# A change to a kernel

A Trainium2 kernel in raw Bass. Each change is traced through the code before it is run; then its result is given, and at the end why.

## The inputs

From the reference program:

~~~python
kernel_name = 'mk_lm_tower_d1_tok_ids256_r4_664faf'
~~~

The reference program's inputs, by name, type and shape:

~~~text
x: int32 [2, 2048]
L0_tok_emb_2: float32 [125000, 64]
L0_tok_emb_3: float32 [125000, 64]
L0_tok_emb_4: float32 [125000, 64]
L0_attn_Wk1: float32 [64, 64]
L0_attn_bk1: float32 [64]
L0_attn_Wk2: float32 [64, 64]
L0_attn_bk2: float32 [64]
L0_attn_Wq1: float32 [64, 64]
L0_attn_bq1: float32 [64]
L0_attn_Wq2: float32 [64, 64]
L0_attn_bq2: float32 [64]
L0_attn_Wv: float32 [64, 64]
L0_attn_bv: float32 [64]
L0_attn_ln_w: float32 [64]
L0_attn_ln_b: float32 [64]
L0_attn_Wo: float32 [64, 64]
L0_attn_bo: float32 [64]
L0_ffn_w1s: float32 [255, 64]
L0_ffn_b1s: float32 [255]
L0_ffn_w2s: float32 [255, 64, 64]
L0_ffn_b2s: float32 [255, 64]
~~~

## The kernel

This version passes the check below. Parts that the changes do not touch are left out, as marked.

~~~python
from contextlib import ExitStack
import concourse.bass as bass
from concourse import mybir
F32 = mybir.dt.float32
BF16 = mybir.dt.bfloat16
I32 = mybir.dt.int32
ALU = mybir.AluOpType
ACT = mybir.ActivationFunctionType
AXX = mybir.AxisListType.X
P = 128
B, T, D = 2, 2048, 64
K = 64
VOCAB = 125000
PRIME = 31
EPS = 1e-5
NT = B * T // P
TB = T // P
GT = 4
HP = GT // 2
NG = NT // GT
GN = GT * P
HN = HP * P
PAR = 64
NW = 9
GW = 32
TOKEN = 2 * D
PW = 2 * D + 2
CH = 4
NB = 3
S = P // 2
ND = PAR // 2
UNIT = 8
FU = PAR // UNIT
SU = 3
NU = FU + SU + 1
OVP = 72
OVD = OVP // 2
SLOTS = PAR * NT * P
OV0 = PAR * S
FAR = 1 << 16
BEYOND = 1 << 20
TWO_PI = 6.283185
ROUND = 12582912.0
GUESS = 1585597824.0
W01, W23, W45, W7, W6 = 0, 2, 10, 42, 106
NBLK = 170
CLS = 5 * D + GW
COLUMNS = [("ID", P), ("MASK", P), ("IOTA", P), ("FREQ", 1), ("OFF", 1), ("ANGLE", 1), ("ROUND", 1), ("EPS", NG // B * 3 * GT), ("W1", P), ("W2", P),
           ("WV", D), ("WO", D), ("HH", P), ("TREE", P), ("CLASS", P), ("B1", 1), ("B2K", 1), ("B2Q", 1), ("BNODE", 1),
           ("LNW", 1), ("LNB", 1), ("BV", D), ("BO", D), ("MEANROW", P), ("TURN", 1), ("KEEP", 1), ("LEAST", 1), ("LATER1", 1), ("LATER2", 1),
           ("SEL", 5 * P), ("TOKEN", NT), ("RANK", OVP)]
C = {}
C_ALL = 0
# ... lines 54 to 56 left out
def summed(g):
    return GT - (g * GT + GT) // TB + g * GT // TB
class Chain:
    def __init__(self, eng, sem):
        self.eng, self.sem, self.n = eng, sem, 0
    def put(self, ins):
        self.n += 1
        ins.then_inc(self.sem, 1)
    def settle(self):
        self.eng.wait_ge(self.sem, self.n)
def build(nc, x, emb2, emb3, emb4, small, nodes, paths, turns, out):
    with ExitStack() as ctx:
        def sb(name, shape, dt=F32):
            return ctx.enter_context(nc.sbuf_tensor(name, shape, dt))
        def psum(name, shape):
            return ctx.enter_context(nc.psum_tensor(name, shape, F32))
        def sem(name):
            return ctx.enter_context(nc.semaphore(name))
        def sems(names):
            return [sem(n) for n in names.split()]
        xq0 = psum("xq0", [P, 512])
        hs0 = psum("hs0", [P, 512])
# ... lines 79 to 82 left out
        cw = sb("cw", [P, C_ALL])
        def const(name, rows=P, n=None):
            return cw[0:rows, C[name]:C[name] + (n or dict(COLUMNS)[name])]
        ident, mask, iota = const("ID"), const("MASK"), const("IOTA")
# ... lines 87 to 116 left out
        xov = sb("xov", [P, OVD, PW])
        pay = xov[:, 0:NT, :]
        ph, pu, pr = (scratch[:, n * 2 * GN:(n + 1) * 2 * GN].rearrange("p (a s) -> p a s", a=2) for n in range(3))
        feat = sb("feat", [P, 2, 2, GN])
        kft, pt = (late[:, n * GN:(n + 1) * GN].rearrange("p (t f) -> p t f", t=GT) for n in (1, 2))
        st = late[:, 3 * GN:4 * GN].rearrange("p (t d) -> p t d", t=2 * GT)
        bits = sb("bits", [P, HN], BF16)
        h2 = pay[:, :, D:TOKEN]
        one = sb("one", [P, NT, PAR], BF16)
        lsum = sb("lsum", [P, PAR], BF16)
        lpart = sb("lpart", [P, PAR], BF16)
        row0 = sb("row0", [P, GT])
        idx1 = sb("idx1", [P, NT], I32)
        wf = sb("wf", [P, NBLK, D])
        path = sb("path", [D + 1, PAR, GW])
        xs = pages[:, 0:ND * PW].rearrange("p (a w) -> p a w", w=PW)
        spare = pages[:, ND * PW:]
        xo = spare[:, 0:4 * PW].rearrange("p (n w) -> p n w", n=4)
        yo = spare[:, 4 * PW:4 * PW + 4 * D].rearrange("p (n d) -> p n d", n=4)
        yTs = spare[:, 1024:1024 + 2 * P]
        vq = sb("vq", [P, OVD])
        wov = sb("wov", [P, SU, UNIT, CLS])
        wlast = att[:].rearrange("p (m d) -> p m d", m=UNIT)
        plast = sb("plast", [D + 1, 2, UNIT, GW])
        x1 = feat[:].rearrange("p a b s -> p (a b s)")[:, 0:NB * 4 * P].rearrange("p (b t s) -> p b t s", b=NB, t=4)
        xb = sb("xb", [P, NB, 4, P])
# ... lines 143 to 147 left out
        zT = scratch[:].rearrange("p (b c s) -> p b c s", b=2, c=5)
        roi = sb("roi", [P, ND], I32)
        rot = sb("rot", [P, CH])
        iov = sb("iov", [P, OVD], I32)
        io4 = sb("io4", [P, 4], I32)
        onesf = sb("onesf", [P, PAR])
        cnt, oca, ocb, oce, occ, exc, cu, cv = (sb(n, [PAR, 1]) for n in ("cnt", "oca", "ocb", "oce", "occ", "exc", "cu", "cv"))
        ge1, page1 = (sb(n, [PAR, OVP]) for n in ("ge1", "page1"))
        ub, vb = (sb(n, [PAR, P]) for n in ("ub", "vb"))
        rowf = sb("rowf", [P, OVD])
        valid = sb("valid", [P, OVD])
        ovx = sb("ovx", [P, OVD], I32)
        ovq = sb("ovq", [P, 4], I32)
        pgi = sb("pgi", [1, OVP + 2], I32)
        slots = nc.dram_tensor("slots", (SLOTS, PW), F32, kind="Internal").ap()
        s_ids, s_ident, s_small, s_wf, s_slot0, s_path = sems("s_ids s_ident s_small s_wf s_slot0 s_path")
        s_xs = [sem(f"s_xs{c}") for c in range(ND // CH)]
        g_clear, dv = sems("g_clear dv")
        d_ids, p_ids, d_idx, d_fold, p_fold, d_wvt, p_wp, d_ready = sems("d_ids p_ids d_idx d_fold p_fold d_wvt p_wp d_ready")
        g_emb = [sem(f"g_emb{g}") for g in range(NG)]
        g_scat = [sem(f"g_scat{g}") for g in range(NG)]
        d_ln1, d_phase, d_mask, d_state, d_keep, d_h2, d_xf = sems("d_ln1 d_phase d_mask d_state d_keep d_h2 d_xf")
        d_bits, d_one, d_rank, d_slot, d_count = sems("d_bits d_one d_rank d_slot d_count")
        p_xT, p_q, p_hid, p_sc, p_phk, p_phq, p_inc, p_y, p_wp2 = sems("p_xT p_q p_hid p_sc p_phk p_phq p_inc p_y p_wp2")
        p_kft, p_hT, p_node, p_mis, p_rank = sems("p_kft p_hT p_node p_mis p_rank")
        a_xp, a_xT, a_hid, a_tk, a_tq, a_turn, a_sin, a_kft, a_yT, a_fT, a_pay = sems(
            "a_xp a_xT a_hid a_tk a_tq a_turn a_sin a_kft a_yT a_fT a_pay")
        p_cnt, d_ovc, p_ovi, d_cmp, p_pg, d_pg, d_ovx = sems("p_cnt d_ovc p_ovi d_cmp p_pg d_pg d_ovx")
        g_ovs, g_ovq, g_load, g_xov, g_all, d_xo, d_vq, d_iov = sems("g_ovs g_ovq g_load g_xov g_all d_xo d_vq d_iov")
        s_wov = [sem(f"s_wov{n}") for n in range(SU)]
        s_plast, s_ploop, s_wlast, s_step = sems("s_plast s_ploop s_wlast s_step")
        p_x, a_xb, a_x, p_lg, a_lg, a_act, d_g, a_g16, d_gr, a_gr16, d_gT = sems("p_x a_xb a_x p_lg a_lg a_act d_g a_g16 d_gr a_gr16 d_gT")
        p_g, d_z, p_mm, a_y, p_y2, d_y = sems("p_g d_z p_mm a_y p_y2 d_y")
        d_yo, g_out, g_ov, g_turn, g_step = sems("d_yo g_out g_ov g_turn g_step")
        def bc_mid(ap, shape):
            return ap.unsqueeze(1).to_broadcast(shape)
        def tile(t):
            return slice(t * P, (t + 1) * P)
        def columns(n, count=1):
            return slice(n * S, (n + count) * S)
        def double_rows(u, n):
            return xs[:, 4 * u + n, :] if u < FU else xov[:, 4 * (u - FU) + n, :] if u < NU - 1 else xo[:, n, :]
        def page_path(u, m, looped):
            return path[:, UNIT * u + m, :] if u < FU else wov[0:D + 1, u - FU, m, 5 * D:] if u < NU - 1 else plast[:, looped, m, :]
        def page_weights(u, m, c):
            return (wov[:, u - FU] if u < NU - 1 else wlast)[:, m, c * D:(c + 1) * D]
        def tiles(g):
            return slice(g * GT, (g + 1) * GT)
        def half(h):
            return slice(h * D, (h + 1) * D)
        ids = x.rearrange("b t -> (b t)")
        xps, qps = xq0[:, 0:HN], xq0[:, HN:2 * HN]
# ... lines 200 to 207 left out
        backps = mr[:, 0:4 * D].rearrange("p (j h d) -> p j h d", j=2, h=2)
        ovps = sc[:].rearrange("p a b -> p (a b)")
        rows_out = out.rearrange("b t d -> (b t) d")
        block = ctx.enter_context(nc.Block())
        @block.sync
        def _(sp):
            rows = ids.rearrange("(n p) -> n p", p=P)
            sp.dma_start(xi[0:NT, 3:3 + P], rows).then_inc(s_ids, 16)
            sp.dma_start(cw[:, P:C_ALL], small[:, P:C_ALL]).then_inc(s_small, 16)
            flat = slots[0:OV0].rearrange("(q a) d -> q (a d)", q=P)
            quarter = (NBLK + 3) // 4
            width, zero = OV0 // P * PW, wf[:].rearrange("p b d -> p (b d)")[:, NBLK * D - OV0 // P * PW // 2:]
            sp.wait_ge(g_clear, 1)
            for n in range(2):
                w = width // 2
                sp.wait_ge(g_emb[n], 16 * 3 * GT)
                sp.dma_start(flat[:, n * w:(n + 1) * w], zero[:, 0:w]).then_inc(s_slot0, 16)
            for n in range(4):
                b0, b1 = n * quarter, min(NBLK, (n + 1) * quarter)
                sp.wait_ge(g_emb[n + 2], 16 * 3 * GT)
                if n == 2:
                    sp.wait_ge(s_slot0, 32)
                sp.dma_start(wf[:, b0:b1, :].rearrange("p b d -> p (b d)"), nodes[:, b0 * D:b1 * D]).then_inc(s_wf, 16)
            sp.wait_ge(g_emb[6], 16 * 3 * GT)
            sp.dma_start(path[:].rearrange("p a w -> p (a w)"), paths).then_inc(s_path, 16)
            for g in range(NG):
                sp.wait_ge(g_scat[g], 16 * GT)
            first = slots[0:OV0].rearrange("(q a) d -> q a d", q=S)
            for c in range(ND // CH):
                for h in range(2):
                    sp.dma_start(xs[h * S:(h + 1) * S, c * CH:(c + 1) * CH, :],
                                 first[:, h * ND + c * CH:h * ND + (c + 1) * CH, :]).then_inc(s_xs[c], 16)
            sp.wait_ge(d_pg, 1)
            nt = sp.value_load(pgi[0:1, OVP + 1:OVP + 2], min_val=1, max_val=OVD // 4 - SU - 1)
            def classes(first):
                return [sp.value_load(pgi[0:1, bass.ds(first + m, 1)], min_val=0, max_val=PAR - 1) for m in range(UNIT)]
            def weights(c):
                return turns[bass.ds(c * P, P), 0:5 * D]
            def columns_of(c):
                return turns[bass.ds(c * P, D + 1), 5 * D:CLS]
            for u in range(SU):
                for m, c in enumerate(classes(u * UNIT)):
                    sp.dma_start(wov[:, u, m, :], turns[bass.ds(c * P, P), :]).then_inc(s_wov[u], 16)
            last = classes(SU * UNIT)
            for m, c in enumerate(last):
                sp.dma_start(plast[:, 0, m, :], columns_of(c)).then_inc(s_plast, 16)
            for m, c in enumerate(last):
                sp.dma_start(wlast[:, m, :], weights(c)).then_inc(s_wlast, 16)
            with sp.Fori(0, nt) as j:
                later = classes(j * UNIT + (SU + 1) * UNIT)
                sp.wait_ge(p_lg, j + NU)
                sp.sem_inc(s_step, 1)
                for m, c in enumerate(later):
                    sp.dma_start(plast[:, 1, m, :], columns_of(c)).then_inc(s_ploop, 16)
                sp.wait_ge(p_mm, j + NU)
                sp.sem_inc(s_step, 1)
                for m, c in enumerate(later):
                    sp.dma_start(wlast[:, m, :], weights(c)).then_inc(s_wlast, 16)
        @block.gpsimd
        def _(pool):
            pool.memset(wf[:].rearrange("p b d -> p (b d)")[:, NBLK * D - OV0 // P * PW // 2:], 0.0).then_inc(g_clear, 1)
            pool.memset(pay[:, :, TOKEN:PW], 0.0).then_inc(g_clear, 1)
            pool.memset(xov[:, NT:OVD, :], 0.0)
            def gather(g):
                for t in range(g * GT, (g + 1) * GT):
                    for j, table in enumerate((emb2, emb3, emb4)):
                        pool.indirect_dma_start(emb[:, t, j, :], None, table,
                                                bass.IndirectOffsetOnAxis(idx[:, j, t:t + 1], 0)).then_inc(g_emb[g], 16)
            def scatter(g):
                pool.wait_ge(d_slot, g + 1)
                pool.wait_ge(a_pay, g + 1)
                for t in range(g * GT, (g + 1) * GT):
                    pool.indirect_dma_start(slots, bass.IndirectOffsetOnAxis(idx1[:, t:t + 1], 0), pay[:, t, :], None,
                                            bounds_check=SLOTS - 1, oob_is_err=False).then_inc(g_scat[g], 16)
            pool.wait_ge(d_idx, 1)
            for g in range(NG):
                gather(g)
            pool.wait_ge(s_slot0, 32)
            for g in range(NG):
                scatter(g)
            pool.wait_ge(d_ovx, 1)
            for g in range(NG):
                pool.wait_ge(g_scat[g], 16 * GT)
            pool.sem_inc(g_turn, 1)
            for n in range(4 * SU):
                pool.indirect_dma_start(xov[:, n, :].bitcast(I32), None, slots.bitcast(I32), bass.IndirectOffsetOnAxis(ovx[:, n:n + 1], 0),
                                        bounds_check=SLOTS - 1, oob_is_err=False).then_inc(g_ovs, 16)
            pool.wait_ge(d_pg, 1)
            nt = pool.value_load(pgi[0:1, OVP + 1:OVP + 2], min_val=1, max_val=OVD // 4 - SU - 1)
            with pool.Fori(0, nt) as j:
                pool.tensor_copy(ovq[:], ovx[:, bass.ds(j * 4 + 4 * SU, 4)]).then_inc(g_ovq, 1)
                pool.wait_ge(g_ovq, j + 1)
                pool.sem_inc(g_step, 1)
                for n in range(4):
                    pool.indirect_dma_start(xo[:, n, :].bitcast(I32), None, slots.bitcast(I32), bass.IndirectOffsetOnAxis(ovq[:, n:n + 1], 0),
                                            bounds_check=SLOTS - 1, oob_is_err=False).then_inc(g_load, 16)
                pool.wait_ge(g_load, j * 64 + 64)
                pool.tensor_copy(xov[:, bass.ds(j * 4 + 4 * SU, 4), :], xo[:]).then_inc(g_xov, 1)
                pool.wait_ge(g_xov, j + 1)
            pool.sem_inc(g_all, 1)
            def scatter_out(index, rows):
                return pool.indirect_dma_start(rows_out, bass.IndirectOffsetOnAxis(index, 0), rows, None,
                                               bounds_check=B * T - 1, oob_is_err=False)
            for n in range(ND):
                if n % 4 == 0:
                    pool.wait_ge(d_y, n // 4 + 1)
                scatter_out(roi[:, n:n + 1], xs[:, n, D:TOKEN]).then_inc(g_out, 16)
            pool.wait_ge(d_iov, 1)
            for n in range(4 * SU):
                if n % 4 == 0:
                    pool.wait_ge(d_y, FU + n // 4 + 1)
                scatter_out(iov[:, n:n + 1], xov[:, n, D:TOKEN]).then_inc(g_out, 16)
            with pool.Fori(0, nt) as j:
                pool.wait_ge(d_yo, j + 1)
                pool.sem_inc(g_step, 1)
                for n in range(4):
                    scatter_out(io4[:, n:n + 1], yo[:, n, :]).then_inc(g_ov, 16)
                pool.wait_ge(g_ov, j * 64 + 64)
                pool.sem_inc(g_turn, 1)
            pool.wait_ge(g_out, 16 * (ND + 4 * SU))
        @block.scalar
        def _(act):
            act.dma_start(xi[1:NT, 0:3], ids.rearrange("(n p) -> n p", p=P)[0:NT - 1, P - 3:P]).then_inc(s_ids, 16)
            act.dma_start(cw[:, 0:P], small[:, 0:P]).then_inc(s_ident, 16)
            act.wait_ge(s_small, 16)
            def centre(g):
                act.wait_ge(d_ln1, g + 1)
                if g >= 2:
                    act.wait_ge(p_y, g - 1)
                for t in range(GT):
                    ins = act.activation(xp[:, g % 2, t, :], tsum[:, g % 2, t, :], ACT.Identity, bias=nbias[:, t:t + 1], scale=ry[:, t:t + 1])
                ins.then_inc(a_xp, 1)
            def turn_x(g):
                act.wait_ge(p_xT, g + 1)
                act.copy(xT[:, g % 2, :], xps).then_inc(a_xT, 1)
            def hidden(g):
                act.wait_ge(p_hid, g + 1)
                act.activation(hid[:].rearrange("q (a h s) -> q h a s", h=2, s=P), mm[:, :, 0:HN].rearrange("q h (a s) -> q h a s", s=P),
                               ACT.Gelu, bias=const("B1")).then_inc(a_hid, 1)
            def phases(g):
                act.wait_ge(p_phq, g + 1)
                act.activation(ph[:, 1, :], mm[:, 0, :], ACT.Tanh, bias=const("B2Q")).then_inc(a_tq, 1)
                act.wait_ge(p_phk, g + 1)
                act.activation(ph[:, 0, :], mm[:, 1, :], ACT.Tanh, bias=const("B2K")).then_inc(a_tk, 1)
                act.wait_ge(a_tk, g + 1)
                act.wait_ge(a_tq, g + 1)
                act.activation(pu[:].bitcast(I32), ph[:], ACT.Identity, bias=const("OFF"), scale=const("FREQ")).then_inc(a_turn, 1)
            def features(g):
                act.wait_ge(d_phase, g + 1)
                if g >= 2:
                    act.wait_ge(p_y, g - 1)
                act.activation(feat[:, g % 2], pr[:], ACT.Sin, bias=const("ANGLE"), scale=TWO_PI).then_inc(a_sin, 1)
            def turn_k(g):
                act.wait_ge(p_kft, g + 1)
                if g:
                    act.wait_ge(p_inc, g)
                act.copy(kft[:], mm[:, 1, :].rearrange("p (t f) -> p t f", t=GT)).then_inc(a_kft, 1)
            def turn_y(g):
                act.wait_ge(p_y, g + 1)
                if g:
                    act.wait_ge(p_wp2, g)
                act.copy(yT[:], yps).then_inc(a_yT, 1)
            def turn_f(g):
                act.wait_ge(p_hT, g + 1)
                if g:
                    act.wait_ge(p_node, g)
                act.copy(fT[:], hps).then_inc(a_fT, 1)
            def payload(g):
                act.wait_ge(d_xf, g + 1)
                act.wait_ge(g_clear, 2)
                act.copy(pay[:, tiles(g), 0:D], xfin[:]).then_inc(a_pay, 1)
            for k in range(NG + 3):
# ... lines 380 to 394 left out
            def turn_pages(u, j=0):
                act.wait_ge(p_x, j + (u + 1))
                if u >= NB:
                    act.wait_ge(d_z, j * 4 + 4 * (u - NB + 1))
                    act.wait_ge(p_lg, j + (u - NB + 1))
                xT4 = (tp1 if u == 1 else tp)[0:D, :].rearrange("p (a b) -> p a b", a=4)
                act.copy(xb[0:D, u % NB], xT4).then_inc(a_xb, 1)
                return xT4
            def left_half(u, xT4):
                act.copy(x1[0:D, u % NB], xT4)
            def right_half(u, xT4):
                act.copy(x1[D:P, u % NB], xT4).then_inc(a_x, 1)
            def both_halves(u, xT4):
                left_half(u, xT4)
                right_half(u, xT4)
            def gates(u, j=0):
                lg = lgps1 if u == 1 else lgps
                act.wait_ge(p_lg, j + (u + 1))
                if u:
                    act.wait_ge(d_g, j + u)
                act.activation(la[:], lg[:, 0:P], ACT.Abs)
                act.activation(s6[:], lg[:, P:2 * P], ACT.Identity, bias=const("KEEP"), scale=const("TURN")).then_inc(a_lg, 1)
                act.wait_ge(a_lg, j + (u + 1))
                act.activation(ge[:], la[:], ACT.Gelu).then_inc(a_act, 1)
            def split(u, j=0):
                act.wait_ge(d_g, j + (u + 1))
                act.copy(g16[:], g32[:]).then_inc(a_g16, 1)
            def split_rest(u, j=0):
                act.wait_ge(d_gr, j + (u + 1))
                if u:
                    act.wait_ge(d_gT, j + u)
                act.copy(gr16[:], gr32[:]).then_inc(a_gr16, 1)
            def results(u, j=0):
                act.wait_ge(p_mm, j + (u + 1))
                if u:
                    act.wait_ge(p_y2, j + u)
                act.copy(yTs[:], zps).then_inc(a_y, 1)
# ... lines 432 to 462 left out
        def _(pe):
# ... lines 464 to 491 left out
            def ranks(g):
# ... lines 493 to 500 left out
                if g:
                    pe.matmul(rankps, ones64[:], bc_mid(lsum[:], [P, GT, PAR]), start=False, stop=False)
                pe.matmul(rankps, onesb[0:1, :], iotab[:].rearrange("p t c -> p (t c)"), start=False, stop=True).then_inc(p_rank, 1)
            def turn_x(g):
                pe.wait_ge(a_xp, g + 1)
                if g:
                    pe.wait_ge(a_xT, g)
                    pe.wait_ge(d_keep, g)
                for p in range(HP):
                    last = pe.transpose(xps[:, tile(p)], xp[:, g % 2, 2 * p:2 * p + 2, :].rearrange("q t d -> q (t d)"), ident)
                last.then_inc(p_xT, 1)
# ... lines 512 to 531 left out
            def base(g):
                for p in range(HP):
                    last = pe.matmul(qps[:, tile(p)], xT[:, g % 2, tile(p)], wqd[:], start=True, stop=True)
                last.then_inc(p_q, 1)
            def turn_h(g):
                pe.wait_ge(d_xf, g + 1)
                if g:
                    pe.wait_ge(a_fT, g)
                    pe.wait_ge(d_bits, g)
                for p in range(HP):
                    last = pe.transpose(hps[:, tile(p)], xfin[:, 2 * p:2 * p + 2, :].rearrange("q t d -> q (t d)"), ident)
                last.then_inc(p_hT, 1)
# ... lines 544 to 554 left out
            def phases(g):
                pe.wait_ge(a_hid, g + 1)
                pe.matmul(mm[:, 0, :], cw[D:P, C["W2"]:C["W2"] + P], hid[D:P, :], start=True, stop=True).then_inc(p_phq, 1)
                pe.matmul(mm[:, 1, :], const("W2", D), hid[0:D, :], start=True, stop=True).then_inc(p_phk, 1)
            def node_scores(g):
                pe.wait_ge(a_fT, g + 1)
                pe.matmul(nodeps, const("TREE"), fT[:], start=True, stop=True).then_inc(p_node, 1)
            def project(g):
                pe.wait_ge(a_yT, g + 1)
                if g:
                    pe.wait_ge(d_h2, g)
                for p in range(HP):
                    last = pe.matmul(yp[:, 1, p * 2 * P:(p + 1) * 2 * P], yT[:, tile(p)], wpd[:], start=True, stop=True)
                last.then_inc(p_wp2, 1)
            def classes(g):
                pe.wait_ge(d_bits, g + 1)
                if g:
                    pe.wait_ge(d_rank, g)
                for p in range(HP):
                    last = pe.matmul(misps[:, tile(p)], bits[:, tile(p)], claw[:], start=True, stop=True)
                last.then_inc(p_mis, 1)
            def keep_busy(count, bank=mm[:, 0, :]):
                for _ in range(count):
                    pe.matmul(bank, tri64[:], sel[:, 0, 0:4, :].rearrange("p c s -> p (c s)"), start=True, stop=True)
# ... lines 579 to 601 left out
            pe.wait_ge(d_count, NG)
            pe.matmul(sc[0:PAR, 1, 0:1], lsum[:], onesb[:, 0:1], start=True, stop=True).then_inc(p_cnt, 1)
            keep_busy(3)
            pe.wait_ge(d_ovc, 1)
            pe.matmul(sc[0:PAR, 1, 1:2], cw[0:PAR, C["MASK"]:C["MASK"] + PAR], oce[:], start=True, stop=True).then_inc(p_ovi, 1)
            keep_busy(6)
            pe.wait_ge(d_cmp, 1)
            pe.matmul(ovps[0:1, 3 * P + OVP:3 * P + OVP + 1], onesf[0:PAR, 0:1], oce[:], start=True, stop=True)
            pe.matmul(ovps[0:1, 3 * P:3 * P + OVP], cw[0:PAR, C["TOKEN"]:C["TOKEN"] + 1], page1[:], start=True, stop=True)
            pe.matmul(ovps[:, 2 * P:2 * P + OVP], ub[:], page1[:], start=True, stop=True)
            pe.matmul(ovps[:, 0:OVP], vb[:], page1[:], start=True, stop=True).then_inc(p_pg, 1)
            def turn_pages(u, j=0):
                if u >= 2:
                    pe.wait_ge(a_x, j + u)
                if u < FU:
                    pe.wait_ge(s_xs[4 * u // CH], 32)
                elif u < NU - 1:
                    pe.wait_ge(g_ovs, 64 * SU)
                else:
                    pe.wait_ge(d_xo, j + 1)
                    pe.matmul(tp[:, 0:D], ones64[:], tri64[:, 0:D], start=True, stop=True)
                for n in range(4):
                    last = pe.transpose((tp1 if u == 1 else tp)[0:D, tile(n)], double_rows(u, n)[:, 0:D], ident)
                last.then_inc(p_x, 1)
            def node_logits(u, j=0, looped=0):
                lg = lgps1 if u == 1 else lgps
                pe.wait_ge(a_xb, j + (u + 1))
                if u >= 2:
                    pe.wait_ge(a_lg, j + u)
                if FU <= u < NU - 1:
                    pe.wait_ge(s_wov[u - FU], 16 * UNIT)
                elif looped:
                    pe.wait_ge(s_ploop, j * (16 * UNIT))
                elif u == NU - 1:
                    pe.wait_ge(s_plast, 16 * UNIT)
                for s in range(2):
                    for n in range(4):
                        rows = slice(n * GW, (n + 1) * GW)
                        pe.matmul(lg[rows, columns(s)], page_path(u, 2 * n + s, looped), xb[0:D + 1, u % NB, n, columns(s)],
                                  start=True, stop=True, tile_position=(0, n * GW))
                for s in range(2):
                    for n in range(4):
                        rows = slice(n * GW, (n + 1) * GW)
                        last = pe.matmul(lg[rows, columns(2 + s)], page_path(u, 2 * n + s, looped)[:, NW - 1:NW].to_broadcast([D + 1, GW]),
                                         xb[0:D + 1, u % NB, n, columns(s)], start=True, stop=True, tile_position=(0, n * GW))
                last.then_inc(p_lg, 1)
            def spread(u, n, j=0):
                pe.wait_ge(d_gT, j + (u + 1))
                if 4 * u + n > 1:
                    pe.wait_ge(d_z, j * 4 + (4 * u + n - 1))
                for c in range(5):
                    last = pe.matmul(gps[n % 2][:, tile(c)], sel[:, n, c, :], gT[:, u % NB, :], start=True, stop=True)
                last.then_inc(p_g, 1)
            def node_products(u, part, j=0):
# ... lines 656 to 659 left out
                z, last = zT[:, u % 2], None
                def product(h, c, weights, first, count, stop):
                    rows = P if c < 4 else D + NW
                    return pe.matmul(zps[half(h), columns(first - 4 * h, count)], weights[0:rows], z[0:rows, c, columns(first, count)],
                                     start=(c == 0), stop=stop)
# ... lines 665 to 675 left out
                else:
                    if u == NU - 1:
                        pe.wait_ge(s_wlast, j * (16 * UNIT) + 16 * UNIT)
                    for c in range(5):
                        for h in range(2):
# ... lines 681 to 693 left out
            pe.wait_ge(s_path, 16)
            pe.wait_ge(d_pg, 1)
            for u in range(2):
                turn_pages(u)
# ... lines 698 to 717 left out
            with pe.Fori(0, nt) as j:
# ... lines 719 to 724 left out
                for n in range(4):
                    spread(u, n, j + 1)
                pe.wait_ge(s_wlast, j * (16 * UNIT) + 2 * 16 * UNIT)
                pe.matmul(tp[:, 0:D], ones64[:], tri64[:, 0:D], start=True, stop=True)
        @block.vector
        def _(dve):
# ... lines 731 to 764 left out
            settle()
            dve.tensor_scalar(lnb64[:], lnb64[:], 1.0 / D, None, ALU.mult).then_inc(d_fold, 1)
            put(dve.tensor_copy(hcat[:, 0:D], const("HH", D, D)))
            put(dve.tensor_tensor(rtmp[:].rearrange("p a b -> p (a b)")[:, 0:P], mask, ident, ALU.subtract))
# ... lines 769 to 787 left out
            put(dve.tensor_copy(wpd[D:P, P:2 * P], yp[D:P, 1, 0:P]))
            dve.wait_ge(g_clear, 2)
            put(dve.tensor_copy(pay[:, :, TOKEN], const("TOKEN")))
            settle()
            dve.wait_ge(d_wvt, 1)
            dve.sem_inc(d_ready, 1)
            def embed(g):
                t0, par = g * GT, g % 2
                dve.wait_ge(g_emb[g], 16 * 3 * GT)
                if g >= 2:
                    dve.wait_ge(a_xp, g - 1)
# ... lines 799 to 805 left out
            def reduce_phase(g):
                dve.wait_ge(a_turn, g + 1)
                if g:
                    dve.wait_ge(a_sin, g)
                dve.scalar_tensor_tensor(out=pr[:], in0=ph[:], scalar=const("FREQ"), in1=pu[:].bitcast(I32), op0=ALU.mult,
                                         op1=ALU.subtract).then_inc(d_phase, 1)
# ... lines 812 to 826 left out
            def statistics(n, src):
                for t in range(0, GT, 2):
                    put(dve.bn_stats(bn[:, n * GT + t:n * GT + t + 2, :].rearrange("p t k -> p (t k)"),
                                     src[:, t:t + 2, :].rearrange("p t d -> p d t")))
            def layernorms(a, r, f):
# ... lines 832 to 863 left out
                if 0 <= f < NG:
# ... lines 865 to 870 left out
                    settle()
                    dve.tensor_tensor(xfin[:, 0:n, :], xfin[:, 0:n, :], ry[:, c:c + n].unsqueeze(2).to_broadcast([P, n, D]), ALU.mult).then_inc(d_xf, 1)
                if 0 <= r < NG:
                    for t in range(GT):
# ... lines 875 to 881 left out
            def causal(g):
                dve.wait_ge(p_sc, g + 1)
                if g:
                    dve.wait_ge(p_y, g)
                dve.tensor_tensor(pt[:], sc[:], bc_mid(mask, [P, GT, P]), ALU.mult).then_inc(d_mask, 1)
            def keep(g):
                dve.wait_ge(p_q, g + 1)
                dve.scalar_tensor_tensor(out=h2[:, tiles(g), :], in0=tsum[:, g % 2], scalar=0.25, in1=qps.rearrange("p (t d) -> p t d", t=GT),
                                         op0=ALU.mult, op1=ALU.add).then_inc(d_keep, 1)
# ... lines 891 to 902 left out
            def choices(g):
                dve.wait_ge(p_node, g + 1)
                if g:
                    dve.wait_ge(p_mis, g)
                dve.tensor_scalar(bits[:], nodeps, const("BNODE"), 0.0, ALU.add, ALU.is_gt).then_inc(d_bits, 1)
            def member(g):
                dve.wait_ge(p_mis, g + 1)
                dve.tensor_single_scalar(one[:, tiles(g), :].rearrange("p t c -> p (t c)"), misps, 0.0, op=ALU.is_equal).then_inc(d_one, 1)
            for k in range(NG + 4):
# ... lines 912 to 931 left out
                if 0 <= k - 4 < NG:
                    place(k - 4)
            dve.wait_ge(p_cnt, 1)
            put(dve.tensor_copy(onesb[:], ident))
            put(dve.tensor_copy(cnt[:], sc[0:PAR, 1, 0:1]))
# ... lines 937 to 939 left out
            settle()
            dve.tensor_scalar(oce[:], ocb[:], -ROUND, 0.0, ALU.add, ALU.max).then_inc(d_ovc, 1)
            dve.wait_ge(p_ovi, 1)
            put(dve.tensor_copy(occ[:], sc[0:PAR, 1, 1:2]))
            dve.wait_ge(d_ovc, 1)
            put(dve.tensor_tensor(exc[:], sc[0:PAR, 1, 1:2], oce[:], ALU.subtract))
            settle()
            put(dve.tensor_scalar(ge1[:], iota[0:PAR, 0:OVP], exc[:], None, ALU.is_ge))
            put(dve.scalar_tensor_tensor(out=cu[:], in0=exc[:], scalar=-float(OV0), in1=cw[0:PAR, C["TOKEN"]:C["TOKEN"] + 1],
                                         op0=ALU.mult, op1=ALU.add))
            put(dve.scalar_tensor_tensor(out=cv[:], in0=exc[:], scalar=float(S), in1=cnt[:], op0=ALU.mult, op1=ALU.add))
            settle()
            put(dve.scalar_tensor_tensor(out=page1[:], in0=iota[0:PAR, 0:OVP], scalar=occ[:], in1=ge1[:],
                                         op0=ALU.is_lt, op1=ALU.mult))
            put(dve.tensor_scalar(ub[:], iota[0:PAR, :], 0.0, cu[:], ALU.mult, ALU.add))
            put(dve.tensor_scalar(vb[:], iota[0:PAR, :], 0.0, cv[:], ALU.mult, ALU.add))
            settle()
            dve.memset(ovx[:], BEYOND).then_inc(d_cmp, 1)
            dve.wait_ge(p_pg, 1)
            dve.wait_ge(d_cmp, 1)
            rank1 = const("RANK")
            for h in range(2):
                rows = half(h)
                mine = lambda ap: ap[rows, h:h + OVP - 1:2]
                put(dve.tensor_tensor(valid[rows], mine(ovps[:, 0:OVP]), mine(rank1), ALU.is_ge))
                put(dve.scalar_tensor_tensor(out=rowf[rows], in0=mine(rank1), scalar=float(PAR), in1=mine(ovps[:, 2 * P:2 * P + OVP]),
                                             op0=ALU.mult, op1=ALU.add))
            put(dve.tensor_scalar(pgi[0:1, 0:OVP], ovps[0:1, 3 * P:3 * P + OVP], -1.0, 0.0, ALU.add, ALU.max))
            put(dve.tensor_scalar(pgi[0:1, OVP:OVP + 1], ovps[0:1, 3 * P + OVP:3 * P + OVP + 1], float(UNIT - 1 - SU * UNIT), float(UNIT),
                                  ALU.add, ALU.max))
            settle()
            put(dve.scalar_tensor_tensor(out=rowf[:], in0=valid[:], scalar=-float(BEYOND), in1=rowf[:],
                                         op0=ALU.mult, op1=ALU.add))
            dve.tensor_single_scalar(pgi[0:1, OVP + 1:OVP + 2], pgi[0:1, OVP:OVP + 1], 3, op=ALU.logical_shift_right).then_inc(d_pg, 1)
            settle()
            dve.tensor_scalar(ovx[:], rowf[:], float(BEYOND - PAR - 1), None, ALU.add).then_inc(d_ovx, 1)
            def products(u, n, j=0):
                dve.wait_ge(p_g, j * 4 + (4 * u + n + 1))
                dve.wait_ge(a_x, j + (u + 1))
                if n == 0 and u >= 2:
                    dve.wait_ge(p_mm, j + (u - 1))
                z, w = zT[:, u % 2, :, tile(n)], gps[n % 2][:, 0:5 * P].rearrange("p (c s) -> p c s", c=5)
                dve.tensor_tensor(z[:, 0:4, :], w[:, 0:4, :], bc_mid(x1[:, u % NB, n, :], [P, 4, P]), ALU.mult)
                dve.tensor_tensor(z[:, 4, :], w[:, 4, :], xb[:, u % NB, n, :], ALU.mult).then_inc(d_z, 1)
            def tokens(c):
                dve.wait_ge(s_xs[c], 32)
                src = xs[:, c * CH:(c + 1) * CH, TOKEN]
                settle()
                put(dve.tensor_scalar(rot[:], src, 0.0, float(FAR + 1), ALU.is_equal, ALU.mult))
                settle()
                put(dve.scalar_tensor_tensor(out=roi[:, c * CH:(c + 1) * CH], in0=src, scalar=-1.0, in1=rot[:], op0=ALU.add, op1=ALU.add))
            def finish(u, j=0):
                dve.wait_ge(p_y2, j + (u + 1))
                by_half = lambda rows: rows.rearrange("p (h i) d -> p h i d", h=2)
                back = backps.rearrange("p i h d -> p h i d")
                if u == NU - 1:
                    dve.tensor_tensor(by_half(yo[:]), by_half(xov[:, bass.ds(j * 4 + 4 * SU, 4), D:TOKEN]), back, ALU.add).then_inc(d_yo, 1)
                else:
                    h = by_half((xs if u < FU else xov)[:, 4 * (u % FU):4 * (u % FU) + 4, D:TOKEN])
                    dve.tensor_tensor(h, h, back, ALU.add).then_inc(d_y, 1)
            def gates(u, j=0):
                dve.wait_ge(a_act, j + (u + 2))
                if u:
                    dve.wait_ge(a_g16, j + u)
                dve.scalar_tensor_tensor(out=g32[:], in0=s6[:], scalar=const("LEAST"), in1=ge[:], op0=ALU.is_gt,
                                         op1=ALU.mult).then_inc(d_g, 1)
            def gates_rest(u, j=0):
                dve.wait_ge(a_g16, j + (u + 1))
                if u:
                    dve.wait_ge(a_gr16, j + u)
                dve.scalar_tensor_tensor(out=gr32[:], in0=g16[:], scalar=const("LATER1"), in1=g32[:], op0=ALU.mult,
                                         op1=ALU.add).then_inc(d_gr, 1)
            def gates_last(u, j=0):
                dve.wait_ge(a_gr16, j + (u + 1))
                if u >= NB:
                    dve.wait_ge(p_g, j * 4 + 4 * (u - NB + 1))
                dve.scalar_tensor_tensor(out=gT[:, u % NB, :], in0=gr16[:], scalar=const("LATER2"), in1=gr32[:], op0=ALU.mult,
                                         op1=ALU.add).then_inc(d_gT, 1)
# ... lines 1018 to 1021 left out
            for n in range(4 * NU):
# ... lines 1023 to 1027 left out
                    (gates, gates_rest, gates_last)[n](1)
                if n % 4 == 0 and 2 <= u + 1 < NU:
                    gates_rest(u + 1)
                if n % 4 == 1 and 2 <= u + 1 < NU:
                    gates_last(u + 1)
                if n % 4 == 1 and u >= 2:
                    finish(u - 2)
                if n % 4 == 3 and u + 2 < NU:
                    gates(u + 2)
                if n == 18:
                    dve.wait_ge(g_all, 1)
                    dve.wait_ge(g_ovs, 64 * SU)
                    dve.tensor_copy(xo[:], xov[:, 4 * SU:4 * SU + 4, :]).then_inc(d_xo, 1)
                    dve.scalar_tensor_tensor(out=vq[:], in0=xov[:, :, TOKEN], scalar=-float(FAR + 1), in1=valid[:],
                                             op0=ALU.add, op1=ALU.mult).then_inc(d_vq, 1)
                    dve.wait_ge(d_vq, 1)
                    dve.tensor_scalar(iov[:], vq[:], float(FAR), None, ALU.add).then_inc(d_iov, 1)
            finish(NU - 2)
            dve.wait_ge(d_iov, 1)
            nt = dve.value_load(pgi[0:1, OVP + 1:OVP + 2], min_val=1, max_val=OVD // 4 - SU - 1)
            with dve.Fori(0, nt) as j:
                u = NU - 1
                dve.wait_ge(p_x, j + NU)
                dve.tensor_copy(xo[:], xov[:, bass.ds(j * 4 + 4 * SU + 4, 4), :]).then_inc(d_xo, 1)
                dve.wait_ge(g_turn, j + 1)
                dve.tensor_copy(io4[:], iov[:, bass.ds(j * 4 + 4 * SU, 4)])
                finish(u, j)
                dve.wait_ge(p_g, j * 4 + 4 * NU)
                gates(u, j + 1)
                gates_rest(u, j + 1)
                gates_last(u, j + 1)
                for n in range(4):
                    products(u, n, j + 1)
def CLASS_OF(np):
    k = np.arange(PAR)
    return 2 * (k % ND) + k // ND
def lay_out_small(np, w):
    a = np.zeros((P, C_ALL), np.float32)
    r = np.arange(P)
    a[:, C["ID"]:C["ID"] + P] = r[:, None] == r[None]
    a[:, C["MASK"]:C["MASK"] + P] = r[:, None] <= r[None]
    a[:, C["IOTA"]:C["IOTA"] + P] = r[None]
    a[:, C["FREQ"]] = 2.0 ** (r % K // 16) / 2
    a[:, C["ROUND"]] = ROUND
# ... lines 1072 to 1074 left out
    eps[:, :, 0], eps[:, :, 2] = 16 * EPS, EPS
    eps[:, :, 1] = EPS * K * (1 + r[:, None, None] + P * np.arange(TB).reshape(TB // GT, GT))
    a[:, C["EPS"]:C["EPS"] + 3 * TB] = eps.reshape(P, 3 * TB)
    sel = a[:, C["SEL"]:C["SEL"] + 5 * P].reshape(P, 5, P)
# ... lines 1079 to 1097 left out
        half = slice(n * D, (n + 1) * D)
# ... lines 1099 to 1120 left out
    for c0, upper, count in ((W01, 0, 2), (W23, 2, 8), (W45, 4, 32)):
# ... lines 1122 to 1134 left out
def lay_out_paths(np, w1s, b1s):
    a = np.zeros((D + 1, PAR, GW), np.float32)
    p = np.arange(PAR)
    nodes = [(1 << level) - 1 + (p >> (6 - level)) for level in range(6)] + [127 + 2 * p, 128 + 2 * p, 63 + p]
    for part in range(3):
        for n, node in enumerate(nodes):
            a[:D, :, part * NW + n] = w1s[node].T
            a[D, :, part * NW + n] = b1s[node]
    return a.reshape(D + 1, PAR * GW)
def lay_out_turns(np, nodes, paths):
    nodes, paths = nodes.reshape(P, NBLK, D), paths.reshape(D + 1, PAR, GW)
    p = CLASS_OF(np)
    a = np.zeros((PAR, P, CLS), np.float32)
    for c, blk in enumerate((W01 + (p >> 5), W23 + (p >> 3), W45 + (p >> 1), W7 + p, W6 + p)):
        a[:, :, c * D:(c + 1) * D] = nodes[:, blk].transpose(1, 0, 2)
    a[:, :D + 1, 5 * D:] = paths[:, p].transpose(1, 0, 2)
    return a.reshape(PAR * P, CLS)
def kernel(**inputs):
# ... lines 1153 to 1165 left out
    args = [nc.dram_tensor(n, a.shape, mybir.dt.from_np(a.dtype), kind="ExternalInput").ap() for n, a in arrays.items()]
    out = nc.dram_tensor("out", (B, T, D), F32, kind="ExternalOutput").ap()
# ... lines 1168 to 1170 left out
~~~

## The check

Each version is built for the chip and then run in the instruction-level simulator with its race detector on. The run must end, and the outputs must be finite and agree with the reference within bounds. A version can fail by a data race, a semaphore race, a deadlock, NaN or inf, wrong values, a read of memory that it has not written, or a refusal by the build. The simulator fills memory that was never written with NaN and refuses most reads of bytes that still belong to an earlier tile.

## Change 1, to the kernel above

~~~diff
--- before.py
+++ after.py
@@ -37,8 +37,8 @@
 OVD = OVP // 2
 SLOTS = PAR * NT * P
 OV0 = PAR * S
+CLEAR = 3
 FAR = 1 << 16
-BEYOND = 1 << 20
 TWO_PI = 6.283185
 ROUND = 12582912.0
 GUESS = 1585597824.0
@@ -154,11 +154,11 @@
         cnt, oca, ocb, oce, occ, exc, cu, cv = (sb(n, [PAR, 1]) for n in ("cnt", "oca", "ocb", "oce", "occ", "exc", "cu", "cv"))
         ge1, page1 = (sb(n, [PAR, OVP]) for n in ("ge1", "page1"))
         ub, vb = (sb(n, [PAR, P]) for n in ("ub", "vb"))
-        rowf = sb("rowf", [P, OVD])
+        rowf = sb("rowf", [1, OVP])
         valid = sb("valid", [P, OVD])
-        ovx = sb("ovx", [P, OVD], I32)
-        ovq = sb("ovq", [P, 4], I32)
+        held = sb("held", [P, OVD], I32)
         pgi = sb("pgi", [1, OVP + 2], I32)
+        pgs = sb("pgs", [1, OVP], I32)
         slots = nc.dram_tensor("slots", (SLOTS, PW), F32, kind="Internal").ap()
         s_ids, s_ident, s_small, s_wf, s_slot0, s_path = sems("s_ids s_ident s_small s_wf s_slot0 s_path")
         s_xs = [sem(f"s_xs{c}") for c in range(ND // CH)]
@@ -172,8 +172,9 @@
         p_kft, p_hT, p_node, p_mis, p_rank = sems("p_kft p_hT p_node p_mis p_rank")
         a_xp, a_xT, a_hid, a_tk, a_tq, a_turn, a_sin, a_kft, a_yT, a_fT, a_pay = sems(
             "a_xp a_xT a_hid a_tk a_tq a_turn a_sin a_kft a_yT a_fT a_pay")
-        p_cnt, d_ovc, p_ovi, d_cmp, p_pg, d_pg, d_ovx = sems("p_cnt d_ovc p_ovi d_cmp p_pg d_pg d_ovx")
-        g_ovs, g_ovq, g_load, g_xov, g_all, d_xo, d_vq, d_iov = sems("g_ovs g_ovq g_load g_xov g_all d_xo d_vq d_iov")
+        p_cnt, d_ovc, p_ovi, d_cmp, p_pg, d_pg, d_rows = sems("p_cnt d_ovc p_ovi d_cmp p_pg d_pg d_rows")
+        s_turn, s_every, d_xo, d_iov = sems("s_turn s_every d_xo d_iov")
+        s_more = [sem(f"s_more{n}") for n in range(SU)]
         s_wov = [sem(f"s_wov{n}") for n in range(SU)]
         s_plast, s_ploop, s_wlast, s_step = sems("s_plast s_ploop s_wlast s_step")
         p_x, a_xb, a_x, p_lg, a_lg, a_act, d_g, a_g16, d_gr, a_gr16, d_gT = sems("p_x a_xb a_x p_lg a_lg a_act d_g a_g16 d_gr a_gr16 d_gT")
@@ -214,19 +215,19 @@
             rows = ids.rearrange("(n p) -> n p", p=P)
             sp.dma_start(xi[0:NT, 3:3 + P], rows).then_inc(s_ids, 16)
             sp.dma_start(cw[:, P:C_ALL], small[:, P:C_ALL]).then_inc(s_small, 16)
-            flat = slots[0:OV0].rearrange("(q a) d -> q (a d)", q=P)
+            flat = slots[0:CLEAR * OV0].rearrange("(q a) d -> q (a d)", q=P)
             quarter = (NBLK + 3) // 4
-            width, zero = OV0 // P * PW, wf[:].rearrange("p b d -> p (b d)")[:, NBLK * D - OV0 // P * PW // 2:]
+            width, zero = CLEAR * OV0 // P * PW, wf[:].rearrange("p b d -> p (b d)")[:, NBLK * D - OV0 // P * PW // 2:]
             sp.wait_ge(g_clear, 1)
-            for n in range(2):
-                w = width // 2
-                sp.wait_ge(g_emb[n], 16 * 3 * GT)
+            for n in range(2 * CLEAR):
+                w = width // (2 * CLEAR)
+                sp.wait_ge(g_emb[n // 2], 16 * 3 * GT)
                 sp.dma_start(flat[:, n * w:(n + 1) * w], zero[:, 0:w]).then_inc(s_slot0, 16)
             for n in range(4):
                 b0, b1 = n * quarter, min(NBLK, (n + 1) * quarter)
-                sp.wait_ge(g_emb[n + 2], 16 * 3 * GT)
+                sp.wait_ge(g_emb[n + CLEAR], 16 * 3 * GT)
                 if n == 2:
-                    sp.wait_ge(s_slot0, 32)
+                    sp.wait_ge(s_slot0, 32 * CLEAR)
                 sp.dma_start(wf[:, b0:b1, :].rearrange("p b d -> p (b d)"), nodes[:, b0 * D:b1 * D]).then_inc(s_wf, 16)
             sp.wait_ge(g_emb[6], 16 * 3 * GT)
             sp.dma_start(path[:].rearrange("p a w -> p (a w)"), paths).then_inc(s_path, 16)
@@ -239,8 +240,24 @@
                                  first[:, h * ND + c * CH:h * ND + (c + 1) * CH, :]).then_inc(s_xs[c], 16)
             sp.wait_ge(d_pg, 1)
             nt = sp.value_load(pgi[0:1, OVP + 1:OVP + 2], min_val=1, max_val=OVD // 4 - SU - 1)
+            def starts(first):
+                return nc.values_load_multi_w_load_instructions(pgs[0:1, bass.ds(first, UNIT)], [mybir.EngineType.SP], min_val=0,
+                                                                max_val=SLOTS - OV0 + PAR - 1)[1]
+            def page_rows(start):
+                return slots[bass.ds(start, S, step=PAR), :]
+            for u in range(SU):
+                for m, start in enumerate(starts(u * UNIT)):
+                    sp.dma_start(xov[half(m % 2), 4 * u + m // 2, :], page_rows(start)).then_inc(s_more[u], 16)
+            with sp.Fori(0, nt) as j:
+                for m, start in enumerate(starts(j * UNIT + SU * UNIT)):
+                    sp.dma_start(xov[half(m % 2), bass.ds(j * 4 + (4 * SU + m // 2), 1), :],
+                                 page_rows(start).unsqueeze(1)).then_inc(s_turn, 16)
+                sp.wait_ge(s_turn, j * (16 * UNIT) + 16 * UNIT)
+                sp.sem_inc(s_step, 1)
+            sp.sem_inc(s_every, 1)
             def classes(first):
-                return [sp.value_load(pgi[0:1, bass.ds(first + m, 1)], min_val=0, max_val=PAR - 1) for m in range(UNIT)]
+                return nc.values_load_multi_w_load_instructions(pgi[0:1, bass.ds(first, UNIT)], [mybir.EngineType.SP], min_val=0,
+                                                                max_val=PAR - 1)[1]
             def weights(c):
                 return turns[bass.ds(c * P, P), 0:5 * D]
             def columns_of(c):
@@ -282,29 +299,14 @@
             pool.wait_ge(d_idx, 1)
             for g in range(NG):
                 gather(g)
-            pool.wait_ge(s_slot0, 32)
+            pool.wait_ge(s_slot0, 32 * CLEAR)
             for g in range(NG):
                 scatter(g)
-            pool.wait_ge(d_ovx, 1)
             for g in range(NG):
                 pool.wait_ge(g_scat[g], 16 * GT)
             pool.sem_inc(g_turn, 1)
-            for n in range(4 * SU):
-                pool.indirect_dma_start(xov[:, n, :].bitcast(I32), None, slots.bitcast(I32), bass.IndirectOffsetOnAxis(ovx[:, n:n + 1], 0),
-                                        bounds_check=SLOTS - 1, oob_is_err=False).then_inc(g_ovs, 16)
             pool.wait_ge(d_pg, 1)
             nt = pool.value_load(pgi[0:1, OVP + 1:OVP + 2], min_val=1, max_val=OVD // 4 - SU - 1)
-            with pool.Fori(0, nt) as j:
-                pool.tensor_copy(ovq[:], ovx[:, bass.ds(j * 4 + 4 * SU, 4)]).then_inc(g_ovq, 1)
-                pool.wait_ge(g_ovq, j + 1)
-                pool.sem_inc(g_step, 1)
-                for n in range(4):
-                    pool.indirect_dma_start(xo[:, n, :].bitcast(I32), None, slots.bitcast(I32), bass.IndirectOffsetOnAxis(ovq[:, n:n + 1], 0),
-                                            bounds_check=SLOTS - 1, oob_is_err=False).then_inc(g_load, 16)
-                pool.wait_ge(g_load, j * 64 + 64)
-                pool.tensor_copy(xov[:, bass.ds(j * 4 + 4 * SU, 4), :], xo[:]).then_inc(g_xov, 1)
-                pool.wait_ge(g_xov, j + 1)
-            pool.sem_inc(g_all, 1)
             def scatter_out(index, rows):
                 return pool.indirect_dma_start(rows_out, bass.IndirectOffsetOnAxis(index, 0), rows, None,
                                                bounds_check=B * T - 1, oob_is_err=False)
@@ -616,7 +618,7 @@
                 if u < FU:
                     pe.wait_ge(s_xs[4 * u // CH], 32)
                 elif u < NU - 1:
-                    pe.wait_ge(g_ovs, 64 * SU)
+                    pe.wait_ge(d_rows, u - FU + 1)
                 else:
                     pe.wait_ge(d_xo, j + 1)
                     pe.matmul(tp[:, 0:D], ones64[:], tri64[:, 0:D], start=True, stop=True)
@@ -954,25 +956,25 @@
             put(dve.tensor_scalar(ub[:], iota[0:PAR, :], 0.0, cu[:], ALU.mult, ALU.add))
             put(dve.tensor_scalar(vb[:], iota[0:PAR, :], 0.0, cv[:], ALU.mult, ALU.add))
             settle()
-            dve.memset(ovx[:], BEYOND).then_inc(d_cmp, 1)
+            dve.sem_inc(d_cmp, 1)
             dve.wait_ge(p_pg, 1)
-            dve.wait_ge(d_cmp, 1)
             rank1 = const("RANK")
+            put(dve.scalar_tensor_tensor(out=rowf[:], in0=rank1[0:1], scalar=float(PAR), in1=ovps[0:1, 2 * P:2 * P + OVP],
+                                         op0=ALU.mult, op1=ALU.add))
+            put(dve.tensor_scalar(pgi[0:1, 0:OVP], ovps[0:1, 3 * P:3 * P + OVP], -1.0, 0.0, ALU.add, ALU.max))
+            put(dve.tensor_scalar(pgi[0:1, OVP:OVP + 1], ovps[0:1, 3 * P + OVP:3 * P + OVP + 1], float(UNIT - 1 - SU * UNIT), float(UNIT),
+                                  ALU.add, ALU.max))
+            settle()
+            put(dve.tensor_single_scalar(rowf[:], rowf[:], -float(PAR + 1), op=ALU.add))
+            settle()
+            put(dve.scalar_tensor_tensor(out=pgs[:], in0=ovps[0:1, 3 * P:3 * P + OVP], scalar=0.0, in1=rowf[:], op0=ALU.is_gt, op1=ALU.mult))
             for h in range(2):
                 rows = half(h)
                 mine = lambda ap: ap[rows, h:h + OVP - 1:2]
                 put(dve.tensor_tensor(valid[rows], mine(ovps[:, 0:OVP]), mine(rank1), ALU.is_ge))
-                put(dve.scalar_tensor_tensor(out=rowf[rows], in0=mine(rank1), scalar=float(PAR), in1=mine(ovps[:, 2 * P:2 * P + OVP]),
-                                             op0=ALU.mult, op1=ALU.add))
-            put(dve.tensor_scalar(pgi[0:1, 0:OVP], ovps[0:1, 3 * P:3 * P + OVP], -1.0, 0.0, ALU.add, ALU.max))
-            put(dve.tensor_scalar(pgi[0:1, OVP:OVP + 1], ovps[0:1, 3 * P + OVP:3 * P + OVP + 1], float(UNIT - 1 - SU * UNIT), float(UNIT),
-                                  ALU.add, ALU.max))
-            settle()
-            put(dve.scalar_tensor_tensor(out=rowf[:], in0=valid[:], scalar=-float(BEYOND), in1=rowf[:],
-                                         op0=ALU.mult, op1=ALU.add))
+            settle()
             dve.tensor_single_scalar(pgi[0:1, OVP + 1:OVP + 2], pgi[0:1, OVP:OVP + 1], 3, op=ALU.logical_shift_right).then_inc(d_pg, 1)
-            settle()
-            dve.tensor_scalar(ovx[:], rowf[:], float(BEYOND - PAR - 1), None, ALU.add).then_inc(d_ovx, 1)
+            put(dve.tensor_scalar(held[:], valid[:], -1.0, None, ALU.mult))
             def products(u, n, j=0):
                 dve.wait_ge(p_g, j * 4 + (4 * u + n + 1))
                 dve.wait_ge(a_x, j + (u + 1))
@@ -988,6 +990,10 @@
                 put(dve.tensor_scalar(rot[:], src, 0.0, float(FAR + 1), ALU.is_equal, ALU.mult))
                 settle()
                 put(dve.scalar_tensor_tensor(out=roi[:, c * CH:(c + 1) * CH], in0=src, scalar=-1.0, in1=rot[:], op0=ALU.add, op1=ALU.add))
+            def tokens_alone(rows, doubles):
+                count = 4
+                return dve.tensor_tensor(rows.bitcast(I32), xov[:, doubles, :].bitcast(I32),
+                                         held[:, doubles].unsqueeze(2).to_broadcast([P, count, PW]), ALU.bitwise_and)
             def finish(u, j=0):
                 dve.wait_ge(p_y2, j + (u + 1))
                 by_half = lambda rows: rows.rearrange("p (h i) d -> p h i d", h=2)
@@ -1034,13 +1040,17 @@
                     finish(u - 2)
                 if n % 4 == 3 and u + 2 < NU:
                     gates(u + 2)
+                if n in (14, 16, 18):
+                    dve.wait_ge(s_more[n // 2 - 7], 16 * UNIT)
+                    tokens_alone(xov[:, 2 * n - 28:2 * n - 24, :], slice(2 * n - 28, 2 * n - 24)).then_inc(d_rows, 1)
                 if n == 18:
-                    dve.wait_ge(g_all, 1)
-                    dve.wait_ge(g_ovs, 64 * SU)
-                    dve.tensor_copy(xo[:], xov[:, 4 * SU:4 * SU + 4, :]).then_inc(d_xo, 1)
-                    dve.scalar_tensor_tensor(out=vq[:], in0=xov[:, :, TOKEN], scalar=-float(FAR + 1), in1=valid[:],
-                                             op0=ALU.add, op1=ALU.mult).then_inc(d_vq, 1)
-                    dve.wait_ge(d_vq, 1)
+                    dve.wait_ge(s_every, 1)
+                    tokens_alone(xo[:], slice(4 * SU, 4 * SU + 4)).then_inc(d_xo, 1)
+                    dve.wait_ge(d_rows, SU)
+                    put(dve.tensor_tensor(vq[:].bitcast(I32), xov[:, :, TOKEN].bitcast(I32), held[:], ALU.bitwise_and))
+                    settle()
+                    put(dve.scalar_tensor_tensor(out=vq[:], in0=vq[:], scalar=-float(FAR + 1), in1=valid[:], op0=ALU.add, op1=ALU.mult))
+                    settle()
                     dve.tensor_scalar(iov[:], vq[:], float(FAR), None, ALU.add).then_inc(d_iov, 1)
             finish(NU - 2)
             dve.wait_ge(d_iov, 1)
@@ -1048,7 +1058,7 @@
             with dve.Fori(0, nt) as j:
                 u = NU - 1
                 dve.wait_ge(p_x, j + NU)
-                dve.tensor_copy(xo[:], xov[:, bass.ds(j * 4 + 4 * SU + 4, 4), :]).then_inc(d_xo, 1)
+                tokens_alone(xo[:], bass.ds(j * 4 + 4 * SU + 4, 4)).then_inc(d_xo, 1)
                 dve.wait_ge(g_turn, j + 1)
                 dve.tensor_copy(io4[:], iov[:, bass.ds(j * 4 + 4 * SU, 4)])
                 finish(u, j)
~~~

### Trace

1. Hunks in order.
- Constants: `CLEAR = 3` added, `BEYOND` removed.
- Buffers: `rowf` becomes [1,72]; `ovx` and `ovq` go; `held` [P,36] I32 and `pgs` [1,72] I32 arrive.
- Semaphores: `d_ovx`, `g_ovs`, `g_ovq`, `g_load`, `g_xov`, `g_all`, `d_vq` go; `d_rows`, `s_turn`, `s_every`, `s_more[0..2]` arrive.
- sync, clearing: six DMAs over `slots[0:12288]`; `g_emb` indices shift.
- sync, pages: overflow pages load into `xov` by row start; class loads go through the multi-load call.
- gpsimd: indirect gathers, the copy loop and `g_all` removed.
- tensor: `d_rows` replaces `g_ovs`.
- vector: start rows, `valid` and `held` computed; `tokens_alone` masks `xov` or `xo`; `vq` is masked first.

2. Clearing sizes. OV0 = 64*64 = 4096 and CLEAR*OV0 = 12288 rows, 96 per q, so width = 96*130 = 12480. w = 12480/6 = 2080. `zero` starts at column 10880 - 2080 = 8800 and has 2080 columns, so each slice fits. `g_emb[n // 2]` gives 0,0,1,1,2,2. The weight pieces wait on `g_emb[3..6]`. The zero source lies in blocks 137 and up, inside piece n=3, and `sp.wait_ge(s_slot0, 32 * CLEAR)` = 96 = 6*16 stands before piece 2. The Pool scatters wait for the same 96.

3. Do the start rows name the right slots? The old valid index was RANK*64 + U - 65. `rowf` forms RANK*64 + U on partition 0, then adds -65 after `settle()`. Every column of `ub` equals `cu`, so partition 0 of the PSUM result holds the same U as the others. The old formula makes RANK equal 64*(p+1) + q%64 + 1 for a used pair, so partition 0 should give the first row of page p, and step 64 walks the next ranks. That odd pages are filled on partition 0 too rests on `lay_out_small`, partly left out. An absent page has class sum 0, so `is_gt` then `mult` gives start 0, which is legal. The largest allowed start, SLOTS - 4096 + 63, plus 63*64 = 4032, is SLOTS - 1, in bounds.

4. Operands. `rowf` takes one PSUM and one SBUF input, and so does `pgs`. The Trainium skill's PSUM page limits VectorE to one PSUM tensor input, which both keep. The bitwise AND uses int32 for both inputs and output; the DVE scalar-operand page states that raw-bit mode preserves the lane bits. `held` is -1.0*valid converted to -1 or 0, so AND keeps or clears every bit, NaN bits included.

5. Is `pgs` visible to SP? It is a `put`; `settle()` comes before the final `pgi` instruction that increments `d_pg`. SP waits `d_pg >= 1`, and `pgi` columns 0..72 are settled as well. The `valid` reads of `ovps` end before that settle, so PE after `d_pg` cannot overwrite them early. `dve.sem_inc(d_cmp, 1)` is sequencer-only, but the `settle()` above it has already waited for `page1`, `ub` and `vb`.

6. SP writes over `pay`, which is `xov[:, 0:32]`. All scatters read `pay`; SP waits on each `g_scat[g]` for 64 before the first page DMA. Static loads: u=0 fills doubles 0..3, u=1 4..7, u=2 8..11, eight DMAs each, so `s_more[u]` ends at 128 = 16*UNIT. Loop j=0 reads `pgs[24:32]` and fills 12..15. j=2 reads 40..47 and fills 20..23. The last legal trip, j=4, reads 56..63 and fills 28..31. `s_turn` is waited at 128*(j+1) each trip, so no later trip's increment can meet an earlier wait. Shapes are [64,130], and in the loop [64,1,130] on both sides.

7. Deadlock? The SP page loop waits only on its own DMAs; then `s_every` rises and the class loads follow. DVE at n=14, 16, 18 waits on `s_more`, and at 18 on `s_every`. Neither needs PE or DVE progress after `d_pg`. PE unit 8 needs `d_rows >= 1`, unit 10 needs 3; these come at DVE n = 14 and 18, within units 3 and 4. Part of PE's schedule is left out, but turning unit 8 belongs several units later. No cycle appears in the printed lines.

8. Same-engine reads on DVE. `tokens_alone` at n=14 reads `held`, written by a `put`. `tokens(c)` contains `settle()`, but its call sites are not printed. `finish(8)` rereads `xov[:,0:4]` after the in-place AND; `dve.wait_ge(d_rows, SU)` at n=18 covers it. `vq` is followed by `settle()` twice. `xo` is rewritten only after `p_x >= j + NU`.

9. Values. A valid row gives (token - 65537)*1 + 65536 = token - 1. An invalid row gives 65536, out of bounds and skipped. `finish` in the loop reads raw `xov`, unmasked. Ranks below 192 are cleared, and a class of more than 192 tokens is needed to reach uncleared rows. The counts cannot be formed from the printed lines. Units 8 to 10 are masked in place before the float add.

10. What went with the removed Pool loop? `pool.memset(xov[:, NT:OVD, :], 0.0)` has no increment. Formerly `g_xov` on a later Pool `tensor_copy`, then `g_all`, stood before DVE's read of `xov[:, :, TOKEN]`, which includes doubles 32..35. Now the chain is memset, later Pool DMAs in program order, `g_emb`/`g_scat`, SP, `s_every`, DVE. The Trainium skill's GPSIMD page says consecutive Pool instructions are no barrier between cores. All gathers and scatters are issued behind the memset on the Pool queue, and their completions are awaited by SP. Whether the detector takes a software DMA's completion as covering the earlier memset stays open; the values read are masked by `held` = 0 when those pages are absent.

11. Removed names. No printed line still uses `BEYOND`, `g_all`, `g_ovs` or `ovx`. The multi-load helper's signature and the register demand of the extra loads are builder matters that the printed lines do not settle.

12. Weighing. Sizes, counts, ordering by `d_pg`, `g_scat`, `s_more`, `s_turn` and `s_every`, and the mask arithmetic all close. The open risks are the unsignalled memset of doubles 32..35 (a possible data race), then uncleared ranks above 191, then the builder. The riskiest new access is DVE's read of all of `xov`, for which `dve.wait_ge(s_every, 1)` closes the DMA part and the Pool queue order carries the memset. The forecast is a pass, with the data race as the main alternative.

Verdict before the run: it passes the check (chance of passing: 62 in 100).

### Result

The version failed with a data race.

~~~text
RaceCondition: Single-core race (core 0)
READ(xov) without proper synchronization with prior op WRITE(xov) which is Pool instruction #7, but this READ is only synchronized with Pool instructions through #6.
Prior Instruction I-1394 :  PL Memset out=[dt.float32@xov_set+4160:[[4680, 128], [1, 520]]] mode=Const constant=0 
Current Instruction I-5210 : DVE TensorTensor wait:S[d_rows]>=3 out=[dt.int32@vq_set:[[36, 128], [1, 36]]] in=[dt.int32@xov_set+128:[[4680, 128], [130, 36]], dt.int32@held_set:[[36, 128], [1, 36]]] op=AluOpType.bitwise_and  update:S[dv]++1
~~~

## Trying a fix

Step 10 found it: Pool #7 at `xov_set+4160` is the unsignalled memset of doubles 32..35, and DVE I-5210 is the masked `vq` read of `xov`. DVE knows Pool only through #6, from `g_clear`. The memset needs its own increment and DVE a wait for it.

~~~diff
--- before.py
+++ after.py
@@ -285,5 +285,5 @@
             pool.memset(wf[:].rearrange("p b d -> p (b d)")[:, NBLK * D - OV0 // P * PW // 2:], 0.0).then_inc(g_clear, 1)
             pool.memset(pay[:, :, TOKEN:PW], 0.0).then_inc(g_clear, 1)
-            pool.memset(xov[:, NT:OVD, :], 0.0)
+            pool.memset(xov[:, NT:OVD, :], 0.0).then_inc(g_clear, 1)
             def gather(g):
                 for t in range(g * GT, (g + 1) * GT):
@@ -789,5 +789,5 @@
             put(dve.tensor_copy(wpd[0:D, 0:P], yp[0:D, 1, 0:P]))
             put(dve.tensor_copy(wpd[D:P, P:2 * P], yp[D:P, 1, 0:P]))
-            dve.wait_ge(g_clear, 2)
+            dve.wait_ge(g_clear, 3)
             put(dve.tensor_copy(pay[:, :, TOKEN], const("TOKEN")))
             settle()
~~~

The third `g_clear` increment completes with the memset, and DVE's wait for 3 precedes both the `vq` read and the loop's possible read of doubles 32..35. The waits for 1 and 2 stay safe because the new increment follows those they count on Pool. Pool waits on nothing before the memset, so no deadlock arises. No space changes. The main risk is a hidden fault later, such as NaN from uncleared rows of `slots`. Chance of passing: 79 in 100.

The patched version passed the check.

The run confirms that one increment and one wait close the race, and that nothing hidden fails on the check's inputs; the patched version was not run on a chip. The patch cures the fault and keeps the change whole. The wait orders more than the race needs: all DVE work after the prologue's wait now follows the memset, though the first read of those doubles is at n == 18. A wait for 3 placed just before that read would also order the two accesses.

## Why change 1 failed

The GPSIMD page of the Trainium skill gives the rule: completion gates what waits on the instruction's semaphore, and it does not hold back the next Pool instruction. Before the change, `g_xov` on a later Pool `tensor_copy`, and then `g_all`, protected the read. The change deleted both, and no Pool compute increment from the memset or after it reached DVE before the read.

The code stores nothing from these bytes: with `max_val` = 5 the loop's `iov` slices end at column 31, and the last prefetch of 32..35 feeds no stored trip.

The trace in hindsight. Step 10 reached the exact place, then left open whether "a software DMA's completion" covers the memset, and step 12 turned that into "the Pool queue order carries the memset". That took issue order for completion, against the page that step 10 itself cites. Between the memset and `s_every` the printed Pool code has no compute instruction with an increment.

Step 10 also leaned on masked values, which do not order two accesses for the race detector. Step 12 therefore forecast a pass on the point that step 10 had left open. Step 10 also says that SP awaits the completions of all gathers: the printed sync block waits on `g_emb[0]` to `g_emb[6]` and NG is 8, so it has no wait on `g_emb[7]`. This slip did not decide the outcome.

Recounting steps 2 and 6 (12480 columns, 96 on `s_slot0`, 128 per trip, doubles 12..31) finds them right. The raw `xov` read in `finish` and the uncleared ranks of step 9 stand in the patched version too, which passed in the simulator.

To carry over. When a change deletes a Pool compute instruction whose increment led to another engine's wait, list the earlier Pool writes without an increment that it covered, and check that each still has a completion semaphore, its own or a later Pool compute instruction's, or an explicit Pool drain with a later increment, reaching its reader; completions of DMAs issued later from Pool do not by themselves supply one.
